# A change to a kernel

A Trainium2 kernel in raw Bass for eight cores. Each change is traced through the code before it is run; then its result is given, and at the end why.

## The inputs

From the reference program:

~~~python
kernel_name = 'mk_seq_preln_d1_jaxref_1024_4bc8af'
~~~

The reference program's inputs, by name, type and shape, before any split over the cores:

~~~text
L0_attn_x: float32 [4, 4096, 1024]
L0_attn_Wq: float32 [1024, 1024]
L0_attn_bq: float32 [1024]
L0_attn_Wk: float32 [1024, 1024]
L0_attn_bk: float32 [1024]
L0_attn_Wv: float32 [1024, 1024]
L0_attn_bv: float32 [1024]
L0_attn_Wo: float32 [1024, 1024]
L0_attn_bo: float32 [1024]
L0_ffn_wqkv: float32 [2, 1024, 1536]
L0_ffn_q_scale: float32 [2, 64]
L0_ffn_k_scale: float32 [2, 64]
L0_ffn_wo: float32 [2, 512, 1024]
L0_ffn_ln_g: float32 [2, 1024]
L0_ffn_ln_b: float32 [2, 1024]
L0_ffn_w1: float32 [2, 1024, 5460]
L0_ffn_b1: float32 [2, 5460]
L0_ffn_w2: float32 [2, 2730, 1024]
L0_ffn_b2: float32 [2, 1024]
~~~

## The kernel

This version passes the check below. Parts that the changes do not touch are left out, as marked.

~~~python
import numpy as np
import ml_dtypes
import contextlib
import dataclasses
import concourse.bass as bass
import concourse.mybir as mybir
from concourse.bass_utils import run_bass_kernel_spmd
from concourse.alu_op_type import AluOpType as OP
F32 = mybir.dt.float32
BF16 = mybir.dt.bfloat16
I32 = mybir.dt.int32
AF = mybir.ActivationFunctionType
AX = mybir.AxisListType.X
bfloat16 = ml_dtypes.bfloat16
B, T, DIM = 4, 4096, 1024
HEADS, HD = 8, 64
HID = 2730
NJ = 22
NEG = -30000.0
TINY = 1e-24
EPS = 1e-5
WIN = 2816
U0 = 508
NOWN = WIN - U0
HALF0 = 2308
NWT = WIN // 128
NXT = 32
GW = 384
NG = 6
RING = 1152
RW1 = 5
OTW = 392
T0 = (-508, 1280)
def kcol(u):
    return (u - 128) % RING
def vslot(u):
    return ((u - 128) % RING) // 128
# ... lines 38 to 70 left out
KVG = [KvGroup(0, 0, 128, 0, 0), KvGroup(0, 128, 384, 4, 0)]
# ... lines 72 to 75 left out
TILES = []
# ... lines 77 to 83 left out
NT = len(TILES)
GT = [[k for k in range(NT) if TILES[k].l == f // NG and TILES[k].g == f % NG] for f in range(2 * NG)]
GN = [sum(TILES[k].m for k in ks) for ks in GT]
def kv_jobs(kg):
    G = KVG[kg]
    return [(1, p) for p in range(4)] + ([(0, p) for p in range(4)] if G.qn else [])
QK0, V0 = [0], [0]
# ... lines 91 to 98 left out
class Order:
    def __init__(self):
        self.steps, self.by, self.turn, self.count = [], {}, dict(a=0, t=0, v=0, b0=0, b1=0), {}
    def put(self, kind, **at):
# ... lines 103 to 105 left out
        holds = {"x": ("t" if s.i % 2 == 0 else "v",) if s.i < NWT else (), "f_tr": ("t",), "f_k": ("a",),
                 "f_v": ("a",), "f_r": ("a",), "f_a": ("a",), "f_b": ("a",), "os": ("a",), "ot": ("t",),
                 "ox2": ("b0", "b1"), "oy": ("v",), "kq": ("a",), "kn": ("v",),
                 "kr": ("t", "v") if s.n == QK0[s.g] else ("v",), "vp": ("a",), "S": ("a",),
                 "T": ("t",), "A": ("v",) if s.h == 0 else (), "wo": ("a",), "l2": ("a",), "w1": ("b0", "b1"),
                 "w2": ("b0",) if s.h == 0 else ("b1",), "xt": ("a",), "wx": ("a",)}.get(kind, ())
        if kind == "A" and s.h > 0:
            s.v = self.turn["v"] - 1
# ... lines 114 to 173 left out
def kv_groups_of(f):
    return [0, 1, 2] if f == 0 else [8, 9] if f == 6 else [f + 2] if f < 6 else [f + 3]
# ... lines 176 to 228 left out
def b_part(f):
    l, nxt = f // NG, f + 1
    lo, hi = (W2N0[f], W2N0[f + 1]) if f >= 0 else (0, 0)
    units = [(k, h) for k in GT[nxt] for h in range(HEADS)] if nxt < 2 * NG else []
    slots = len(units) + 3 if units else 2 * (hi - lo)
    parts = [(n, j) for n in range(lo, hi) for j in range(NJ)]
    out, first, later, at_part, started = [], {}, {}, 0, []
    if 0 <= nxt + 1 < 2 * NG:
        out.append(("kvl", dict(g=kv_groups_of(nxt + 1)[0])))
    def ffn(upto):
        nonlocal at_part
        while at_part < upto:
            n, j0 = parts[at_part]
            j1 = min(NJ, j0 + upto - at_part)
            if j0 == 0:
                if lo + 4 <= n + 3 < hi and not (n + 3 == hi - 1 and units):
                    out.append(("rl", dict(i=n + 3)))
                if n + 1 < hi:
                    out.append(("ra", dict(i=n + 1)))
                if n + 2 < hi and l:
                    out.append(("rx", dict(i=n + 2)))
                out.append(("w2", dict(l=l, g=f, i=n, h=W2N[n][2], j0=j0, j1=j1)))
            else:
                out.append(("wp", dict(l=l, i=n, h=W2N[n][2], j0=j0, j1=j1)))
            if j1 == NJ:
                out.append(("we", dict(l=l, i=n)))
                out.append(("st", dict(l=l, i=n)))
                if l == 0:
                    started.append(n)
            at_part += j1 - j0
    if nxt == 0:
        out.append(("xl", dict(i=0)))
    for k in range(slots):
        goal, half = len(parts) * (k + 1) // slots, len(parts) * (2 * k + 1) // (2 * slots)
        if 0 <= f < NG and k in (2, 10, 18) and 3 * f + k // 8 < 16:
            q = 3 * f + k // 8
            out.append(("w1c", dict(l=1, i=q)) if q < 8 else ("w2c", dict(l=1, i=q - 8)))
        if 0 <= k - 3 < len(units):
            out.append(("C", dict(i=units[k - 3][0], h=units[k - 3][1])))
        if 0 <= k - 2 < len(units):
            out.append(("N", dict(i=units[k - 2][0], h=units[k - 2][1])))
        if k < len(units):
            out.append(("S", dict(i=units[k][0], h=units[k][1])))
        ffn(half)
        out += first.get(k, [])
        if started and started[0] < parts[min(at_part, len(parts) - 1)][0]:
            n = started.pop(0)
            out.append(("xc", dict(i=n)))
            later.setdefault(min(k + 1, slots - 1), []).append(("xt", dict(i=n)))
        if 0 <= k - 3 < len(units):
            out.append(("A", dict(i=units[k - 3][0], h=units[k - 3][1])))
        if 0 <= k - 2 < len(units):
            out.append(("T", dict(i=units[k - 2][0], h=units[k - 2][1])))
        ffn(goal)
        if 0 <= k - 3 < len(units):
            at, h = units[k - 3]
            if h == HEADS - 1:
                out.append(("ov", dict(i=at)))
                if at == GT[nxt][-1]:
                    out.append(("wo", dict(i=at)))
# ... lines 289 to 303 left out
        for kind, at in piece:
# ... lines 305 to 309 left out
    for kind, at in part:
# ... lines 311 to 317 left out
        for kind, at in a_part(f, left):
            o.put(kind, **at)
        part, left = b_part(f)
        for kind, at in part:
# ... lines 322 to 324 left out
ORDER = whole_order()
STEPS, BY = ORDER.steps, ORDER.by
def key_pieces(tile):
    out, p, n = [], 0, 128 * tile.nk
    while p < n:
        w = min(n - p, RING - kcol(tile.k0 + p), 512 - p if p < 512 else n - p)
        out.append((p, kcol(tile.k0 + p), w))
        p += w
    return out
def mask_pieces(tile):
    if tile.mask == 4:
        return [(0, 128), (512, 128)]
    n = 128 * tile.nk
    return [(p, min(512, n - p)) for p in range(0, n, 512)]
def x2_no(i):
    return 16 * len([k for k in range(3, i + 1) if k % 8 == i % 8])
def xf_no(i):
    return 16 * len([k for k in range(3, i + 1) if k % 3 == i % 3])
def xin_no(i):
    return 16 * sum(3 if TILES[k].m == 4 else 2 for k in range(i % 2, i + 1, 2))
def v_last(l, g):
    of = [BY["vp", n].a for n in range(V0[KV0[l] + g + 1])]
    return [max(a for a in of if a % 2 == q) // 2 + 1 for q in range(2)]
def av_done(u):
    if u % HEADS == HEADS - 1:
        return 1, BY["A", u].v + 1
    return 0, 7 * (u // HEADS) + u % HEADS + 1
def _rotary_tables(t_abs):
    half = np.arange(0, HD, 2, dtype=np.float64)
    inv_freq = 1.0 / 10000.0 ** (half / HD)
    tt = t_abs.astype(np.float64)
    fr = tt[:, None] * inv_freq[None, :]
    base = (half + 0.4 * HD) / (1.4 * HD)
    power = (tt - T // 2) / 256.0
    sc = base[None, :] ** power[:, None]
    dup = lambda a: np.concatenate([a, a], axis=1)
    cos, sin, sc = dup(np.cos(fr)), dup(np.sin(fr)), dup(sc)
    sign = np.where(np.arange(HD) < 32, -1.0, 1.0)[None, :]
    tabs = [8.0 * cos * sc, 8.0 * sin * sc * sign, cos / sc, sin / sc * sign]
    return np.stack([np.tile(a.T, (2, 1)) for a in tabs], axis=1).astype(bfloat16)
def _masks(t0):
    r, c = np.arange(128)[:, None], np.arange(640)[None, :]
    out = []
    for i in range(5):
        bad = (c < r) | (c > r + 512) | (t0 + 128 * i + c < 0)
        out.append(np.where(bad, NEG, 0.0))
    q, k = U0 + np.arange(4)[:, None], 384 + np.arange(128)[None, :]
    mini = np.where((k > q) | (t0 + k < 0), NEG, 0.0)
    out[4] = np.concatenate([out[4][:, 0:128], out[4][:, 512:640]], axis=1)
    return np.concatenate(out, axis=1).astype(bfloat16), mini.astype(bfloat16)
# ... lines 375 to 378 left out
    rows = np.zeros((NWT, 3, 16, 64), np.float32)
    for i in range(NWT):
        lo = t0 + 128 * i
        ca, cb = (lo + ra) // 64, (lo + rb) // 64
        top = (lo + 127) // 64
        rows[i, 0] = np.where(c > top, NEG, 0.0)
# ... lines 385 to 396 left out
def _summary_columns(tok):
    out = np.zeros((NXT * 128, 64), np.float32)
    for r in range(NXT * 128):
        t = tok[r]
        if t == 0:
            out[r, 0] = 1.0
        elif 0 < t <= 4032:
            out[r, (t + 63) // 64] = 1.0 / 64
    return out.reshape(NXT, 128, 64).transpose(1, 0, 2).reshape(128, NXT * 64).astype(bfloat16)
def _prep_core(inp, b, s):
# ... lines 407 to 414 left out
    left, rows = _outer_mask_rows(t0)
# ... lines 416 to 421 left out
        for hh in range(2):
# ... lines 423 to 445 left out
    for l in range(2):
# ... lines 447 to 449 left out
        d[f"qk{l}"] = np.ascontiguousarray(np.stack(
            [np.tile(np.asarray(inp[n][l]), 2) for n in ("L0_ffn_q_scale", "L0_ffn_k_scale")], axis=1))
        d[f"lgb{l}"] = np.concatenate([cols(inp["L0_ffn_ln_g"][l]), cols(inp["L0_ffn_ln_b"][l])], axis=1)
        w1, b1 = np.asarray(inp["L0_ffn_w1"][l]), np.asarray(inp["L0_ffn_b1"][l])
# ... lines 454 to 465 left out
def build_program():
    nc = bass.Bass("TRN2", target_bir_lowering=False)
    es = contextlib.ExitStack()
    def din(name, shape, dt=F32):
        return nc.dram_tensor(name, list(shape), dt, kind="ExternalInput").ap()
# ... lines 471 to 495 left out
    out_d = nc.dram_tensor("out", [NOWN, DIM], F32, kind="ExternalOutput").ap()
    def dsp(name, shape, dt=F32):
        return nc.dram_tensor(name, list(shape), dt, kind="Internal").ap()
# ... lines 499 to 505 left out
    def sem(name):
        return es.enter_context(nc.semaphore(name))
    with es:
        def sbt(name, shape, dt, at=es):
            return at.enter_context(nc.sbuf_tensor(name, list(shape), dt))[:]
        ident = sbt("identb", [128, 128], BF16)
# ... lines 512 to 521 left out
        b1 = [sbt(f"b1b{l}", [128, 44], F32) for l in range(2)]
        sta = sbt("sta", [128, 16], F32)
        bst = sbt("bst", [128, 24], F32)
        phc = sbt("phc", [128, 1], F32)
        wqkv = sbt("wqkvb", [128, 12288], BF16)
        wo = sbt("wob", [128, 4096], BF16)
# ... lines 528 to 558 left out
        kr = sbt("kring", [128, 4 * RING], BF16)
        vr = sbt("vring", [128, 9 * 512], BF16)
        qb = sbt("qb", [128, 4 * 388], BF16)
        rot = sbt("rotb", [128, 4 * GW], BF16)
        xTb = sbt("xTb", [128, 8 * GW], BF16)
        sq = [sbt(f"sq{i}", [128, GW], BF16) for i in range(2)]
        raw = [sbt(f"raw{i}", [128, GW], BF16) for i in range(2)]
        rhl = sbt("rhl", [48, GW], BF16)
        t2 = [sbt(f"t2{i}", [128, GW], BF16) for i in range(2)]
        nx, ny = (sbt(nm, [48, GW], F32) for nm in ("nx", "ny"))
        prs = sbt("pr", [128, 1920], BF16)
        pr = [prs[:, 640 * i:640 * i + 640] for i in range(3)]
        na, nb = (prs.bitcast(F32)[0:48, GW * i:GW * i + GW] for i in range(2))
        pT = [sbt(f"pT{i}", [128, 640], BF16) for i in range(2)]
        ng = sbt("ng", [128, 12], F32)
        oT = sbt("oT", [128, 4 * OTW], BF16)
        xin = [sbt(f"xin{i}", [128, DIM], F32) for i in range(2)]
# ... lines 576 to 586 left out
        pg = es.enter_context(nc.psum_tensor("pg", [128, 1024], F32))[:]
        pa = [es.enter_context(nc.psum_tensor(f"pa{i}", [128, 1024], F32))[:] for i in range(2)]
        ptb = es.enter_context(nc.psum_tensor("pt", [128, 1024], BF16))[:]
        pv = es.enter_context(nc.psum_tensor("pv", [128, 512], F32))[:]
        ptf, pvb = ptb.bitcast(F32), pv.bitcast(BF16)
        pab = [pa[i].bitcast(BF16) for i in range(2)]
        full_a, free_a = [sem("full_a0"), sem("full_a1")], [sem("free_a0"), sem("free_a1")]
        full_t, free_t = sem("full_t"), sem("free_t")
        full_v, free_v = sem("full_v"), sem("free_v")
# ... lines 596 to 625 left out
        s_ph, s_hT = sem("phase"), sem("hT_half")
        s_kd, s_kx = sem("k_rotated"), sem("k_roots")
        s_mx, s_nrm, s_av = sem("s_max"), sem("s_norm"), sem("av_done")
        s_lst, s_lln, s_lrs, s_lap = (sem(nm) for nm in ("h_stat", "h_ln", "h_rstd", "h_apply"))
        s_rad0, s_rad, s_xc = sem("rs_b2"), sem("rs_add"), sem("x1_cast")
        def slot_a(a):
            return pa[a % 2], a // 2
        N_C0, N_C1 = 2, 17
        def mask_of(tile, p, w):
            if tile.mask == 5:
                return minit[0:4, p:p + w]
            lo = 640 * tile.mask + (tile.mc + p if tile.mask < 4 else p // 4)
            return maskt[:, lo:lo + w]
        def own(u):
            return u - U0
        def sync_program(sy):
            sy.dma_start(out=ident, in_=ident_d).then_inc(s_c0, 16)
            sy.dma_start(out=xr[0], in_=xs_d[0]).then_inc(s_x[0], 16)
            sy.dma_start(out=ind, in_=ind_d).then_inc(s_c0, 16)
            for s in STEPS:
# ... lines 646 to 694 left out
                elif k == "kvl":
                    G = KVG[s.g]
# ... lines 697 to 716 left out
                elif k == "xl":
                    X = TILES[i]
# ... lines 719 to 733 left out
                    else:
                        sy.dma_start(out=xin[i % 2][:, 512:1024], in_=src[r0 - 1:r0 + 127, 512:1024]
                                     ).then_inc(s_xin[i % 2], 16)
                elif k == "xtl":
                    if l == 1:
                        w = W2OF[NT // 2 - 1, 1]
                        sy.wait_ge(s_rst[w % 4], 16 * (w // 4 + 1))
                        sy.wait_ge(s_rad, W2N0[2 * NG - 1])
                        sy.wait_ge(s_tail, 16)
                    src = xf_d if l == 0 else x1_d
                    sy.dma_start(out=xtl, in_=src[NOWN - 1:NOWN, 512:1024]).then_inc(s_xtl, 16)
                elif k == "w2ld" and l == 1:
                    sy.wait_ge(full_b[1], BY["w2", W2N0[NG] - 1].b1 + 1)
                    sy.wait_ge(s_w2c, 128)
                    for c in range(2):
# ... lines 749 to 751 left out
                elif k == "rl":
                    f, at, hf = W2N[i]
                    X = TILES[at]
# ... lines 755 to 767 left out
                elif k == "rx":
                    f, at, hf = W2N[i]
                    X = TILES[at]
# ... lines 771 to 776 left out
        def gpsimd_program(gp):
            gp.memset(eps, EPS)
            gp.memset(tiny, TINY).then_inc(s_init, 1)
            for s in STEPS:
# ... lines 781 to 790 left out
                elif k == "ph":
# ... lines 792 to 794 left out
                        gp.wait_ge(s_xfs[q % 3], xf_no(q))
                    for q in range(2):
                        gp.wait_ge(s_xts[q], 16 * (NWT // 2))
                    gp.memset(phc, 0.0).then_inc(s_ph, 1)
                elif k == "wqld":
                    if l == 0:
                        gp.wait_ge(s_pi, NXT)
                        gp.dma_start(out=wo.rearrange("p (c f) -> p c f", c=4), in_=wo_d[0]).then_inc(s_wo, 16)
                        gp.wait_ge(s_xn, NXT)
                    else:
# ... lines 805 to 807 left out
                elif k == "wold":
                    old = BY["wx", 0].a
                    gp.wait_ge(full_a[old % 2], old // 2 + 1)
                    gp.dma_start(out=wo.rearrange("p (c f) -> p c f", c=4), in_=wo_d[1]).then_inc(s_wo, 16)
                elif k == "w2ld" and l == 0:
                    for c in range(2):
                        gp.dma_start(out=w2s[:, 11 * DIM * c:11 * DIM * (c + 1)].rearrange("p (c f) -> p c f", c=11),
                                     in_=w2_d[l][:, 11 * c:11 * c + 11, :]).then_inc(s_w2, 16)
                elif k == "w1c":
                    j0, j1 = 3 * i, min(3 * i + 3, NJ)
                    gp.dma_start(out=w1b_d[l][j0:j1], in_=w1_d[l][j0:j1]).then_inc(s_w1c[i] if l == 0 else s_w1c1, 16)
                elif k == "w2c":
                    j0, j1 = 3 * i, min(3 * i + 3, NJ)
# ... lines 821 to 840 left out
                elif k == "wm":
                    X, W = TILES[i], BY["wo", i]
# ... lines 843 to 866 left out
                elif k == "st":
                    f, at, hf = W2N[i]
                    X, W = TILES[at], BY["w2", i]
# ... lines 870 to 873 left out
                elif k == "xt":
                    f, at, hf = W2N[i]
                    X = TILES[at]
# ... lines 877 to 883 left out
        def tensor_program(t):
            t.wait_ge(s_c0, 16 * N_C0)
            for s in STEPS:
# ... lines 887 to 986 left out
                elif k == "kq":
                    G = KVG[s.g]
# ... lines 989 to 998 left out
                elif k == "kr":
                    J, G = BY["kq", n], KVG[s.g]
# ... lines 1001 to 1007 left out
                    if last:
                        mm.then_inc(full_t, 1)
                    t.wait_ge(free_v, s.v)
                    t.matmul(pv[:, 0:w], swapm, raw[n % 2][:, 0:w], start=True, stop=True).then_inc(full_v, 1)
                elif k == "kn":
                    G = KVG[s.g]
# ... lines 1014 to 1017 left out
                    t.matmul(pv[:, 0:w], spread[:, 128 * j:128 * j + 128], rhl[:, off:off + w], start=True,
                             stop=True).then_inc(full_v, 1)
                elif k == "vp":
                    t.wait_ge(s_xT, 32 * (s.g + 1))
# ... lines 1022 to 1025 left out
                                      wqkv[:, 1536 * c + 1024:1536 * c + 1536], start=(c == 0), stop=(c == 7))
                    mm.then_inc(full_a[s.a % 2], 1)
                elif k == "S":
                    X, h = TILES[i], s.h
                    ro = 64 * (h % 2)
                    if h == 0:
                        t.wait_ge(free_v, BY["kn", QK0[KV0[X.l] + X.g + 1] - 1].v + 1)
                    t.wait_ge(free_a[s.a % 2], a)
                    q0 = 388 * (h // 2) + (X.qc if X.m == 128 else 0)
                    for p, kc, w in key_pieces(X):
                        kc += RING * (h // 2)
                        t.matmul(ps[0:X.m, p:p + w], qb[ro:ro + 64, q0:q0 + X.m], kr[ro:ro + 64, kc:kc + w],
                                 start=(p % 512 == 0), stop=False, tile_position=(ro, 0))
                    for p, w in mask_pieces(X):
                        mm = t.matmul(ps[0:X.m, p:p + w], ident[0:X.m, 0:X.m], mask_of(X, p, w),
                                      start=False, stop=True)
                    mm.then_inc(full_a[s.a % 2], 1)
                elif k == "T":
                    X = TILES[i]
                    t.wait_ge(s_nrm, n + 1)
                    t.wait_ge(free_t, s.t)
                    for j in range(X.nk):
                        mm = t.transpose(ptb[:, 128 * j:128 * j + X.m], pr[n % 3][0:X.m, 128 * j:128 * j + 128],
                                         ident[0:X.m, 0:X.m])
                    mm.then_inc(full_t, 1)
                elif k == "A":
                    X, h = TILES[i], s.h
                    ro = 64 * (h % 2)
                    t.wait_ge(free_t, BY["T", n].t + 1)
                    if h == 0:
                        for q, no in enumerate(v_last(X.l, X.g)):
                            t.wait_ge(free_a[q], no)
                        t.wait_ge(free_v, s.v)
                    for j in range(X.nk):
                        v0 = 512 * vslot(X.k0 + 128 * j) + 64 * h
                        mm = t.matmul(pv[ro:ro + 64, 128 * (h // 2):128 * (h // 2) + X.m], vr[:, v0:v0 + 64],
                                      pT[n % 2][:, 128 * j:128 * j + X.m], start=(j == 0), stop=(j == X.nk - 1),
                                      tile_position=(0, ro))
                    if h == HEADS - 1:
                        mm.then_inc(full_v, 1)
                    else:
                        mm.then_inc(s_av, 1)
                elif k == "wo":
                    X, V = TILES[i], BY["A", HEADS * i]
                    t.wait_ge(free_v, V.v + 1)
                    t.wait_ge(s_wo, 16 * (X.l + 1))
                    t.wait_ge(free_a[s.a % 2], a)
# ... lines 1073 to 1086 left out
                elif k == "l2":
                    X = TILES[i]
# ... lines 1089 to 1109 left out
                elif k in ("w2", "wp"):
                    f, at, hf = W2N[i]
                    X = TILES[at]
# ... lines 1113 to 1134 left out
        def scalar_program(sc):
            def rstd(st, m, ln_sem, ln_no, done):
                sc.activation(out=st[0:m, 2:3], in_=st[0:m, 1:2], func=AF.Ln, bias=eps[0:m, :]).then_inc(ln_sem, 1)
                sc.wait_ge(ln_sem, ln_no)
                sc.activation(out=st[0:m, 3:4], in_=st[0:m, 2:3], func=AF.Exp, scale=-0.5).then_inc(done, 1)
# ... lines 1140 to 1142 left out
            for s in STEPS:
# ... lines 1144 to 1154 left out
                elif k == "xe":
                    X = BY["x", i]
# ... lines 1157 to 1180 left out
                elif k == "oe":
                    S = BY["os", i].a
# ... lines 1183 to 1199 left out
                elif k == "oy":
                    sc.wait_ge(full_v, s.v + 1)
                    if i >= 2:
                        sc.wait_ge(s_xts[i % 2], 16 * (i // 2))
                    sc.copy(out=xfT[i % 2], in_=pvb).then_inc(free_v, 1)
                elif k == "kq":
                    G = KVG[s.g]
                    w = G.wd if s.h else G.qn
                    sc.wait_ge(full_a[s.a % 2], a + 1)
                    if n >= 2:
                        sc.wait_ge(full_v, BY["kr", n - 2].v + 1)
                        sc.wait_ge(s_kd, n - 1)
                    sc.activation(out=sq[n % 2][:, 0:w], in_=ps[:, 0:w], func=AF.Square)
                    sc.activation(out=raw[n % 2][:, 0:w], in_=ps[:, 0:w], func=AF.Identity,
                                  scale=qk[G.l][:, s.h:s.h + 1]).then_inc(free_a[s.a % 2], 1)
                elif k == "vp":
                    sc.wait_ge(full_a[s.a % 2], a + 1)
                    v0 = 512 * vslot(KVG[s.g].u0 + 128 * i)
                    sc.copy(out=vr[:, v0:v0 + 512], in_=ps[:, 0:512]).then_inc(free_a[s.a % 2], 1)
                elif k == "S":
                    X = TILES[i]
                    m, w = X.m, 128 * X.nk
                    sc.wait_ge(s_mx, n + 1)
                    if n >= 3:
                        sc.wait_ge(full_t, BY["T", n - 3].t + 1)
                    sc.activation(out=pr[n % 3][0:m, 0:w], in_=ps[0:m, 0:w], func=AF.Exp,
                                  bias=ng[0:m, n % 4:n % 4 + 1],
                                  accum_out=ng[0:m, 4 + n % 4:5 + n % 4]).then_inc(free_a[s.a % 2], 1)
                elif k == "C" and n % 2 == 0:
                    X = TILES[i]
                    sc.wait_ge(full_t, BY["T", n].t + 1)
                    if n >= 2:
                        which, no = av_done(n - 2)
                        sc.wait_ge(full_v if which else s_av, no)
                    pick = lambda tt: tt.rearrange("p (j q) -> p j q", q=128)[:, 0:X.nk, 0:X.m]
                    sc.copy(out=pick(pT[0]), in_=pick(ptb)).then_inc(free_t, 1)
                elif k == "l1":
                    m = TILES[i].m
                    sc.wait_ge(s_lst, i + 1)
                    rstd(sta[:, 4 * (i % 4):4 * (i % 4) + 4], m, s_lln, i + 1, s_lrs)
                elif k == "w1":
                    w = GN[s.g]
                    sc.wait_ge(full_b[0], s.b0 + 1)
                    if n >= 2:
                        sc.wait_ge(free_b[1], BY["w1", n - 2].b1 + 1)
                    sc.activation(out=gl[n % 2][:, 0:w], in_=pg[:, 0:w], func=AF.Gelu,
                                  bias=b1[l][:, i:i + 1]).then_inc(free_b[0], 1)
                elif k == "l2":
                    X = TILES[i]
                    qc = X.qc
                    sc.wait_ge(full_a[s.a % 2], a + 1)
                    if s.g > 0:
                        sc.wait_ge(full_b[1], BY["w1", NJ * s.g - 1].b1 + 1)
                    for c in range(4, 8):
                        if c == 7:
# ... lines 1255 to 1275 left out
        def kq_home(s):
            G = KVG[s.g]
            if s.h:
                kc = RING * s.i + kcol(G.u0)
                return kr[:, kc:kc + G.wd]
            qc = 388 * s.i + (G.qc if G.qn == GW else 0)
            return qb[:, qc:qc + G.qn]
        def vector_program(v):
            def stats(first, second, st, done, m=128):
                v.bn_stats(out=bst[0:m, 0:6], in_=first)
                v.bn_stats(out=bst[0:m, 6:12], in_=second)
                v.drain()
                v.bn_aggr(out=st[0:m, 0:2], in_=bst[0:m, 0:12].rearrange("p (k s) -> p k s", k=2)).then_inc(done, 1)
# ... lines 1289 to 1292 left out
            for s in STEPS:
# ... lines 1294 to 1380 left out
                elif k == "kr":
                    J, G = BY["kq", n], KVG[s.g]
# ... lines 1383 to 1393 left out
                elif k == "kx":
# ... lines 1395 to 1406 left out
                    elif i < 4:
# ... lines 1408 to 1412 left out
                        v.scalar_tensor_tensor(out=y, in0=q, scalar=1.5, in1=y, op0=OP.add,
                                               op1=OP.mult).then_inc(s_kx, 1)
                    else:
                        v.wait_ge(s_kx, 5 * s.g + 4)
                        if s.g > 0:
                            v.wait_ge(full_v, BY["kn", QK0[s.g] - 1].v + 1)
                        v.tensor_copy(out=rhl[:, 0:w], in_=y)
                        v.drain()
                        v.tensor_tensor(out=rhl[32:48, 0:w], in0=y[32:48, :], in1=rhl[32:48, 0:w],
                                        op=OP.subtract).then_inc(s_kx, 1)
                elif k == "kn":
                    w = KVG[s.g].wd if s.h else KVG[s.g].qn
                    home = kq_home(s)
                    v.wait_ge(full_v, s.v + 1)
                    v.wait_ge(s_kd, n + 1)
                    v.tensor_tensor(out=home, in0=pv[:, 0:w], in1=home, op=OP.mult).then_inc(free_v, 1)
                elif k == "S":
                    X = TILES[i]
                    m, w = X.m, 128 * X.nk
                    v.wait_ge(full_a[s.a % 2], a + 1)
                    v.tensor_reduce(out=ng[0:m, n % 4:n % 4 + 1], in_=ps[0:m, 0:w], axis=AX, op=OP.max,
                                    negate=True).then_inc(s_mx, 1)
                elif k == "N":
                    X = TILES[i]
                    m, w = X.m, 128 * X.nk
                    rz = ng[0:m, 8 + n % 4:9 + n % 4]
                    S = BY["S", n].a
                    v.wait_ge(free_a[S % 2], S // 2 + 1)
                    v.reciprocal(out=rz, in_=ng[0:m, 4 + n % 4:5 + n % 4])
                    v.drain()
                    v.tensor_scalar(out=pr[n % 3][0:m, 0:w], in0=pr[n % 3][0:m, 0:w], scalar1=rz, scalar2=None,
                                    op0=OP.mult).then_inc(s_nrm, 1)
                elif k == "C" and n % 2 == 1:
                    X = TILES[i]
                    v.wait_ge(full_t, BY["T", n].t + 1)
                    if n >= 2:
                        which, no = av_done(n - 2)
                        v.wait_ge(full_v if which else s_av, no)
                    pick = lambda tt: tt.rearrange("p (j q) -> p j q", q=128)[:, 0:X.nk, 0:X.m]
                    v.tensor_copy(out=pick(pT[1]), in_=pick(ptb)).then_inc(free_t, 1)
                elif k == "ov":
                    X, V = TILES[i], BY["A", HEADS * i]
                    v.wait_ge(full_v, V.v + 1)
                    if n > 0:
                        old = BY["wo", n - 1].a
# ... lines 1458 to 1463 left out
                    v.tensor_copy(out=oc[:, :, 1 + X.qc:1 + X.qc + X.m],
                                  in_=pv.rearrange("p (j q) -> p j q", q=128)[:, :, 0:X.m]).then_inc(free_v, 1)
                elif k == "wm":
                    X, W = TILES[i], BY["wo", i]
# ... lines 1468 to 1472 left out
                elif k == "wx":
                    v.wait_ge(full_a[s.a % 2], a + 1)
                    v.wait_ge(s_xtl, 16 * (l + 1))
                    v.tensor_tensor(out=xtl, in0=ps[0:1, 0:512], in1=xtl, op=OP.add).then_inc(s_tw, 1)
                    v.wait_ge(s_tw, l + 1)
                    v.memset(phc, 0.0).then_inc(free_a[s.a % 2], 1)
# ... lines 1479 to 1495 left out
                elif k == "l2":
                    X = TILES[i]
# ... lines 1498 to 1528 left out
def core_slice(o, c):
    if c % 2 == 0:
        return o, c // 2, slice(0, HALF0)
    return o[HALF0 - U0 - T0[1] :], c // 2, slice(HALF0, T)
def kernel(**inputs):
    nc = build_program()
    in_maps = [_prep_core(inputs, c // 2, c % 2) for c in range(8)]
    res = run_bass_kernel_spmd(nc, in_maps, core_ids=list(range(8)))
    out = np.zeros((B, T, DIM), np.float32)
    for c in range(8):
        rows, b, place = core_slice(res.results[c]["out"], c)
        out[b, place, :] = rows
    return out
~~~

## The check

Each version is built for the chip and then run in the instruction-level simulator with its race detector on. The run must end, and the outputs must be finite and agree with the reference within bounds. A version can fail by a data race, a semaphore race, a deadlock, NaN or inf, wrong values, a read of memory that it has not written, or a refusal by the build. The simulator fills memory that was never written with NaN and refuses most reads of bytes that still belong to an earlier tile.

## Change 1, to the kernel above

~~~diff
--- before.py
+++ after.py
@@ -106,8 +106,8 @@
         holds = {"x": ("t" if s.i % 2 == 0 else "v",) if s.i < NWT else (), "f_tr": ("t",), "f_k": ("a",),
                  "f_v": ("a",), "f_r": ("a",), "f_a": ("a",), "f_b": ("a",), "os": ("a",), "ot": ("t",),
                  "ox2": ("b0", "b1"), "oy": ("v",), "kq": ("a",), "kn": ("v",),
-                 "kr": ("t", "v") if s.n == QK0[s.g] else ("v",), "vp": ("a",), "S": ("a",),
-                 "T": ("t",), "A": ("v",) if s.h == 0 else (), "wo": ("a",), "l2": ("a",), "w1": ("b0", "b1"),
+                 "kr": ("t", "v") if s.n == QK0[s.g] else ("v",), "vp": ("a",), "S": ("a", "a"),
+                 "A": ("v",) if s.h == 0 else (), "wo": ("a",), "l2": ("a",), "w1": ("b0", "b1"),
                  "w2": ("b0",) if s.h == 0 else ("b1",), "xt": ("a",), "wx": ("a",)}.get(kind, ())
         if kind == "A" and s.h > 0:
             s.v = self.turn["v"] - 1
@@ -229,7 +229,7 @@
 def b_part(f):
     l, nxt = f // NG, f + 1
     lo, hi = (W2N0[f], W2N0[f + 1]) if f >= 0 else (0, 0)
-    units = [(k, h) for k in GT[nxt] for h in range(HEADS)] if nxt < 2 * NG else []
+    units = [(k, h) for k in GT[nxt] for h in range(4)] if nxt < 2 * NG else []
     slots = len(units) + 3 if units else 2 * (hi - lo)
     parts = [(n, j) for n in range(lo, hi) for j in range(NJ)]
     out, first, later, at_part, started = [], {}, {}, 0, []
@@ -241,8 +241,6 @@
             n, j0 = parts[at_part]
             j1 = min(NJ, j0 + upto - at_part)
             if j0 == 0:
-                if lo + 4 <= n + 3 < hi and not (n + 3 == hi - 1 and units):
-                    out.append(("rl", dict(i=n + 3)))
                 if n + 1 < hi:
                     out.append(("ra", dict(i=n + 1)))
                 if n + 2 < hi and l:
@@ -250,6 +248,8 @@
                 out.append(("w2", dict(l=l, g=f, i=n, h=W2N[n][2], j0=j0, j1=j1)))
             else:
                 out.append(("wp", dict(l=l, i=n, h=W2N[n][2], j0=j0, j1=j1)))
+            if j0 < 12 <= j1 and lo + 4 <= n + 3 < hi and not (n + 3 == hi - 1 and units):
+                out.append(("rl", dict(i=n + 3)))
             if j1 == NJ:
                 out.append(("we", dict(l=l, i=n)))
                 out.append(("st", dict(l=l, i=n)))
@@ -260,29 +260,25 @@
         out.append(("xl", dict(i=0)))
     for k in range(slots):
         goal, half = len(parts) * (k + 1) // slots, len(parts) * (2 * k + 1) // (2 * slots)
-        if 0 <= f < NG and k in (2, 10, 18) and 3 * f + k // 8 < 16:
-            q = 3 * f + k // 8
+        if 0 <= f < NG and k in (1, 5, 9) and 3 * f + k // 4 < 16:
+            q = 3 * f + k // 4
             out.append(("w1c", dict(l=1, i=q)) if q < 8 else ("w2c", dict(l=1, i=q - 8)))
-        if 0 <= k - 3 < len(units):
-            out.append(("C", dict(i=units[k - 3][0], h=units[k - 3][1])))
-        if 0 <= k - 2 < len(units):
-            out.append(("N", dict(i=units[k - 2][0], h=units[k - 2][1])))
+        if 0 <= k - 1 < len(units):
+            out += [(kind, dict(i=units[k - 1][0], h=units[k - 1][1])) for kind in ("N", "T")]
         if k < len(units):
             out.append(("S", dict(i=units[k][0], h=units[k][1])))
+        if 0 <= k - 3 < len(units):
+            out.append(("A", dict(i=units[k - 3][0], h=units[k - 3][1])))
         ffn(half)
         out += first.get(k, [])
         if started and started[0] < parts[min(at_part, len(parts) - 1)][0]:
             n = started.pop(0)
             out.append(("xc", dict(i=n)))
             later.setdefault(min(k + 1, slots - 1), []).append(("xt", dict(i=n)))
-        if 0 <= k - 3 < len(units):
-            out.append(("A", dict(i=units[k - 3][0], h=units[k - 3][1])))
-        if 0 <= k - 2 < len(units):
-            out.append(("T", dict(i=units[k - 2][0], h=units[k - 2][1])))
         ffn(goal)
         if 0 <= k - 3 < len(units):
             at, h = units[k - 3]
-            if h == HEADS - 1:
+            if h == 3:
                 out.append(("ov", dict(i=at)))
                 if at == GT[nxt][-1]:
                     out.append(("wo", dict(i=at)))
@@ -345,10 +341,12 @@
 def v_last(l, g):
     of = [BY["vp", n].a for n in range(V0[KV0[l] + g + 1])]
     return [max(a for a in of if a % 2 == q) // 2 + 1 for q in range(2)]
-def av_done(u):
-    if u % HEADS == HEADS - 1:
-        return 1, BY["A", u].v + 1
-    return 0, 7 * (u // HEADS) + u % HEADS + 1
+def av_done(n):
+    if n % 4 == 3:
+        return 1, BY["A", n].v + 1
+    return 0, 3 * (n // 4) + n % 4 + 1
+def pair_turns(n):
+    return BY["S", n].a - 1, BY["S", n].a
 def _rotary_tables(t_abs):
     half = np.arange(0, HD, 2, dtype=np.float64)
     inv_freq = 1.0 / 10000.0 ** (half / HD)
@@ -561,15 +559,15 @@
         qb = sbt("qb", [128, 4 * 388], BF16)
         rot = sbt("rotb", [128, 4 * GW], BF16)
         xTb = sbt("xTb", [128, 8 * GW], BF16)
-        sq = [sbt(f"sq{i}", [128, GW], BF16) for i in range(2)]
-        raw = [sbt(f"raw{i}", [128, GW], BF16) for i in range(2)]
-        rhl = sbt("rhl", [48, GW], BF16)
-        t2 = [sbt(f"t2{i}", [128, GW], BF16) for i in range(2)]
-        nx, ny = (sbt(nm, [48, GW], F32) for nm in ("nx", "ny"))
-        prs = sbt("pr", [128, 1920], BF16)
-        pr = [prs[:, 640 * i:640 * i + 640] for i in range(3)]
-        na, nb = (prs.bitcast(F32)[0:48, GW * i:GW * i + GW] for i in range(2))
-        pT = [sbt(f"pT{i}", [128, 640], BF16) for i in range(2)]
+        prs = sbt("pr", [128, 3 * 1280], BF16)
+        pTs = sbt("pT", [128, 2 * 1280], BF16)
+        pr = [prs[:, 1280 * i:1280 * i + 1280] for i in range(3)]
+        pT = [pTs[:, 1280 * i:1280 * i + 1280] for i in range(2)]
+        nx, ny, na, nb = (prs.bitcast(F32)[0:48, GW * i:GW * i + GW] for i in range(4))
+        t2 = [prs[:, 3072 + GW * i:3072 + GW * i + GW] for i in range(2)]
+        sq = [pTs[:, GW * i:GW * i + GW] for i in range(2)]
+        raw = [pTs[:, 768 + GW * i:768 + GW * i + GW] for i in range(2)]
+        rhl = pTs[0:48, 1536:1536 + GW]
         ng = sbt("ng", [128, 12], F32)
         oT = sbt("oT", [128, 4 * OTW], BF16)
         xin = [sbt(f"xin{i}", [128, DIM], F32) for i in range(2)]
@@ -626,6 +624,7 @@
         s_ph, s_hT = sem("phase"), sem("hT_half")
         s_kd, s_kx = sem("k_rotated"), sem("k_roots")
         s_mx, s_nrm, s_av = sem("s_max"), sem("s_norm"), sem("av_done")
+        s_pT = [sem(f"pT_in{i}") for i in range(3)]
         s_lst, s_lln, s_lrs, s_lap = (sem(nm) for nm in ("h_stat", "h_ln", "h_rstd", "h_apply"))
         s_rad0, s_rad, s_xc = sem("rs_b2"), sem("rs_add"), sem("x1_cast")
         def slot_a(a):
@@ -734,6 +733,15 @@
                     else:
                         sy.dma_start(out=xin[i % 2][:, 512:1024], in_=src[r0 - 1:r0 + 127, 512:1024]
                                      ).then_inc(s_xin[i % 2], 16)
+                elif k == "T":
+                    X = TILES[i]
+                    rows, c = max(X.m, 16), 2 * X.nk
+                    sy.wait_ge(s_nrm, n + 1)
+                    if n >= 2:
+                        which, no = av_done(n - 2)
+                        sy.wait_ge(full_v if which else s_av, no)
+                    sy.dma_start_transpose(out=pT[n % 2].rearrange("p (c q) -> p c q", q=128)[:, 0:c, 0:rows],
+                                           in_=pr[n % 3][0:rows, 0:128 * c]).then_inc(s_pT[n % 3], 16)
                 elif k == "xtl":
                     if l == 1:
                         w = W2OF[NT // 2 - 1, 1]
@@ -795,7 +803,7 @@
                         gp.wait_ge(s_xfs[q % 3], xf_no(q))
                     for q in range(2):
                         gp.wait_ge(s_xts[q], 16 * (NWT // 2))
-                    gp.memset(phc, 0.0).then_inc(s_ph, 1)
+                    gp.memset(prs[0:16, :], 0.0).then_inc(s_ph, 1)
                 elif k == "wqld":
                     if l == 0:
                         gp.wait_ge(s_pi, NXT)
@@ -1026,47 +1034,43 @@
                                       wqkv[:, 1536 * c + 1024:1536 * c + 1536], start=(c == 0), stop=(c == 7))
                     mm.then_inc(full_a[s.a % 2], 1)
                 elif k == "S":
-                    X, h = TILES[i], s.h
-                    ro = 64 * (h % 2)
-                    if h == 0:
+                    X = TILES[i]
+                    if s.h == 0:
                         t.wait_ge(free_v, BY["kn", QK0[KV0[X.l] + X.g + 1] - 1].v + 1)
-                    t.wait_ge(free_a[s.a % 2], a)
-                    q0 = 388 * (h // 2) + (X.qc if X.m == 128 else 0)
+                    turns = pair_turns(n)
+                    for turn in turns:
+                        t.wait_ge(free_a[turn % 2], turn // 2)
+                    q0 = 388 * s.h + (X.qc if X.m == 128 else 0)
                     for p, kc, w in key_pieces(X):
-                        kc += RING * (h // 2)
-                        t.matmul(ps[0:X.m, p:p + w], qb[ro:ro + 64, q0:q0 + X.m], kr[ro:ro + 64, kc:kc + w],
-                                 start=(p % 512 == 0), stop=False, tile_position=(ro, 0))
-                    for p, w in mask_pieces(X):
-                        mm = t.matmul(ps[0:X.m, p:p + w], ident[0:X.m, 0:X.m], mask_of(X, p, w),
-                                      start=False, stop=True)
-                    mm.then_inc(full_a[s.a % 2], 1)
-                elif k == "T":
+                        for ro, turn in zip((0, 64), turns):
+                            t.matmul(pa[turn % 2][0:X.m, p:p + w], qb[ro:ro + 64, q0:q0 + X.m],
+                                     kr[ro:ro + 64, RING * s.h + kc:RING * s.h + kc + w], start=(p % 512 == 0), stop=False,
+                                     tile_position=(ro, 0))
+                    for turn in turns:
+                        for p, w in mask_pieces(X):
+                            mm = t.matmul(pa[turn % 2][0:X.m, p:p + w], ident[0:X.m, 0:X.m], mask_of(X, p, w),
+                                          start=False, stop=True)
+                        mm.then_inc(full_a[turn % 2], 1)
+                elif k == "A":
                     X = TILES[i]
-                    t.wait_ge(s_nrm, n + 1)
-                    t.wait_ge(free_t, s.t)
-                    for j in range(X.nk):
-                        mm = t.transpose(ptb[:, 128 * j:128 * j + X.m], pr[n % 3][0:X.m, 128 * j:128 * j + 128],
-                                         ident[0:X.m, 0:X.m])
-                    mm.then_inc(full_t, 1)
-                elif k == "A":
-                    X, h = TILES[i], s.h
-                    ro = 64 * (h % 2)
-                    t.wait_ge(free_t, BY["T", n].t + 1)
-                    if h == 0:
+                    t.wait_ge(s_pT[n % 3], 16 * (n // 3 + 1))
+                    if s.h == 0:
                         for q, no in enumerate(v_last(X.l, X.g)):
                             t.wait_ge(free_a[q], no)
                         t.wait_ge(free_v, s.v)
                     for j in range(X.nk):
-                        v0 = 512 * vslot(X.k0 + 128 * j) + 64 * h
-                        mm = t.matmul(pv[ro:ro + 64, 128 * (h // 2):128 * (h // 2) + X.m], vr[:, v0:v0 + 64],
-                                      pT[n % 2][:, 128 * j:128 * j + X.m], start=(j == 0), stop=(j == X.nk - 1),
-                                      tile_position=(0, ro))
-                    if h == HEADS - 1:
+                        for hh in range(2):
+                            v0 = 512 * vslot(X.k0 + 128 * j) + 128 * s.h + 64 * hh
+                            c0 = 128 * (X.nk * hh + j)
+                            mm = t.matmul(pv[64 * hh:64 * hh + 64, 128 * s.h:128 * s.h + X.m], vr[:, v0:v0 + 64],
+                                          pT[n % 2][:, c0:c0 + X.m], start=(j == 0), stop=(j == X.nk - 1),
+                                          tile_position=(0, 64 * hh))
+                    if s.h == 3:
                         mm.then_inc(full_v, 1)
                     else:
                         mm.then_inc(s_av, 1)
                 elif k == "wo":
-                    X, V = TILES[i], BY["A", HEADS * i]
+                    X, V = TILES[i], BY["A", 4 * i]
                     t.wait_ge(free_v, V.v + 1)
                     t.wait_ge(s_wo, 16 * (X.l + 1))
                     t.wait_ge(free_a[s.a % 2], a)
@@ -1219,20 +1223,14 @@
                 elif k == "S":
                     X = TILES[i]
                     m, w = X.m, 128 * X.nk
-                    sc.wait_ge(s_mx, n + 1)
-                    if n >= 3:
-                        sc.wait_ge(full_t, BY["T", n - 3].t + 1)
-                    sc.activation(out=pr[n % 3][0:m, 0:w], in_=ps[0:m, 0:w], func=AF.Exp,
-                                  bias=ng[0:m, n % 4:n % 4 + 1],
-                                  accum_out=ng[0:m, 4 + n % 4:5 + n % 4]).then_inc(free_a[s.a % 2], 1)
-                elif k == "C" and n % 2 == 0:
-                    X = TILES[i]
-                    sc.wait_ge(full_t, BY["T", n].t + 1)
-                    if n >= 2:
-                        which, no = av_done(n - 2)
-                        sc.wait_ge(full_v if which else s_av, no)
-                    pick = lambda tt: tt.rearrange("p (j q) -> p j q", q=128)[:, 0:X.nk, 0:X.m]
-                    sc.copy(out=pick(pT[0]), in_=pick(ptb)).then_inc(free_t, 1)
+                    for hh, turn in enumerate(pair_turns(n)):
+                        u = 2 * n + hh
+                        sc.wait_ge(s_mx, u + 1)
+                        if n >= 3 and hh == 0:
+                            sc.wait_ge(s_pT[n % 3], 16 * (n // 3))
+                        sc.activation(out=pr[n % 3][0:m, w * hh:w * hh + w], in_=pa[turn % 2][0:m, 0:w], func=AF.Exp,
+                                      bias=ng[0:m, u % 4:u % 4 + 1],
+                                      accum_out=ng[0:m, 4 + u % 4:5 + u % 4]).then_inc(free_a[turn % 2], 1)
                 elif k == "l1":
                     m = TILES[i].m
                     sc.wait_ge(s_lst, i + 1)
@@ -1429,29 +1427,26 @@
                 elif k == "S":
                     X = TILES[i]
                     m, w = X.m, 128 * X.nk
-                    v.wait_ge(full_a[s.a % 2], a + 1)
-                    v.tensor_reduce(out=ng[0:m, n % 4:n % 4 + 1], in_=ps[0:m, 0:w], axis=AX, op=OP.max,
-                                    negate=True).then_inc(s_mx, 1)
+                    for hh, turn in enumerate(pair_turns(n)):
+                        u = 2 * n + hh
+                        v.wait_ge(full_a[turn % 2], turn // 2 + 1)
+                        v.tensor_reduce(out=ng[0:m, u % 4:u % 4 + 1], in_=pa[turn % 2][0:m, 0:w], axis=AX, op=OP.max,
+                                        negate=True).then_inc(s_mx, 1)
                 elif k == "N":
                     X = TILES[i]
                     m, w = X.m, 128 * X.nk
-                    rz = ng[0:m, 8 + n % 4:9 + n % 4]
-                    S = BY["S", n].a
-                    v.wait_ge(free_a[S % 2], S // 2 + 1)
-                    v.reciprocal(out=rz, in_=ng[0:m, 4 + n % 4:5 + n % 4])
+                    c = 2 * n % 4
+                    for turn in pair_turns(n):
+                        v.wait_ge(free_a[turn % 2], turn // 2 + 1)
+                    v.reciprocal(out=ng[0:m, 8 + c:10 + c], in_=ng[0:m, 4 + c:6 + c])
                     v.drain()
-                    v.tensor_scalar(out=pr[n % 3][0:m, 0:w], in0=pr[n % 3][0:m, 0:w], scalar1=rz, scalar2=None,
-                                    op0=OP.mult).then_inc(s_nrm, 1)
-                elif k == "C" and n % 2 == 1:
-                    X = TILES[i]
-                    v.wait_ge(full_t, BY["T", n].t + 1)
-                    if n >= 2:
-                        which, no = av_done(n - 2)
-                        v.wait_ge(full_v if which else s_av, no)
-                    pick = lambda tt: tt.rearrange("p (j q) -> p j q", q=128)[:, 0:X.nk, 0:X.m]
-                    v.tensor_copy(out=pick(pT[1]), in_=pick(ptb)).then_inc(free_t, 1)
+                    for hh in range(2):
+                        half = pr[n % 3][0:m, w * hh:w * hh + w]
+                        no = v.tensor_scalar(out=half, in0=half, scalar1=ng[0:m, 8 + c + hh:9 + c + hh], scalar2=None,
+                                             op0=OP.mult)
+                    no.then_inc(s_nrm, 1)
                 elif k == "ov":
-                    X, V = TILES[i], BY["A", HEADS * i]
+                    X, V = TILES[i], BY["A", 4 * i]
                     v.wait_ge(full_v, V.v + 1)
                     if n > 0:
                         old = BY["wo", n - 1].a
~~~

### Trace

1. The hunks in order.
 - `put`: `S` now holds `("a", "a")`, and `T` no longer holds `t`.
 - `b_part`: four units per tile (head pairs). `C` is gone, `N`/`T` come one slot after `S`, `A` three slots after it, placed before `ffn(half)`. `rl` moves to the crossing of j = 12, and `w1c`/`w2c` move to slots 1, 5, 9.
 - `av_done` is rewritten and `pair_turns` is new.
 - SBUF: `prs` [128,3840] and `pTs` [128,2560], with nx, ny, na, nb, t2, sq, raw and rhl as views.
 - Semaphores: three `s_pT`.
 - Sync: a `T` branch with `dma_start_transpose`.
 - GpSimd: the `ph` memset now writes `prs[0:16, :]`.
 - Tensor: paired `S`, paired `A`, `T` removed, `wo` index 4*i.
 - Scalar: paired Exp, `C` removed.
 - Vector: paired max, `N` on two columns, `C` removed, `ov` index 4*i.

2. Turns. The body of `put` is left out. Existing two-turn holds use different names, so the repeated name is new. If each name takes `turn` and advances it, as the use `s.v = self.turn["v"] - 1` suggests, `s.a` keeps the later turn and `pair_turns` gives (a-1, a). As an example of the counts, a pair of turns 7, 8: `pa[1]` would wait `free_a[1] >= 3`, `pa[0]` would wait `free_a[0] >= 4`. Consecutive turns always have opposite parity, so the two heads use separate pairs of banks. Each turn gets one `full_a` increment from its last mask matmul and one `free_a` from its Exp, so the counts stay exact.

3. Score matmuls. Do the row tiles 0 and 64 share a bank? The Trainium skill's PSUM page warns that two row tiles must not write one bank at once. Here `ro` 0 goes to `pa[turns[0]]` and 64 to `pa[turns[1]]`. The `start=(p % 512 == 0)` clears fire once per bank, at p = 0 and p = 512. The query column `388 * s.h` and ring offset `RING * s.h` equal the old `h // 2`. No shared bank remains.

4. Value matmuls. Inside one pair, hh = 0 and 1 interleave with `start=(j == 0)` in one bank `pv`. Could the second start erase the first's bits? Outputs are partitions 0-63 and 64-127, and the same page says groups in different quadrants of a bank are independent. Each half accumulates j = 0..nk-1 in its own two quadrants. Earlier pairs lie in other columns and are already complete, so cleared bits leave their data intact. The value column `128*s.h + 64*hh` is head 2*s.h+hh, as before, and `ov` finds the same layout.

5. Transposed layout. Exp puts head hh at `w*hh`, w = 128*nk, so block `nk*hh + j` starts at 128 times that. `A` reads `c0 = 128 * (X.nk * hh + j)`. With nk = 5 there are c = 10 blocks, 1280 columns, the full slot. `rearrange` gives 10 blocks of 128, and out [128, c, rows] matches in [rows, 128c] element by element.
 The dtype is bf16, the destination is SBUF, the queue is SP (HWDGE), rows are 128 or 16, and slot starts step by 2560 bytes. These meet the listed limits if the tensor bases are 32-byte aligned. The Trainium skill does not say how the builder treats a three-dimensional output.

6. The mini tile. With m = 4, `rows = 16` reads rows 4-15 that Exp does not write. Are those bytes ever unwritten? `gp.memset(prs[0:16, :], 0.0)` covers all three slots. Later nx/ny/na/nb writes may leave odd bit patterns there. They become columns 4-15 of each block, while `A` takes `c0:c0 + X.m`, four columns. No bad value reaches PSUM.

7. That memset may land on bytes of earlier scoped tensors. It follows the waits on `s_xfs` and both `s_xts[q] >= 16 * (NWT // 2)`, and `s_ph` fires at its completion. Final stores sit at the end of the outer chain: PE transpose, scalar copy, store. The outer lines are partly left out, but the printed waits are the same gate that opens the memory to the later phase. The old `phc` write was a carrier, and `phc` is still allocated.

8. Slot reuse, by hand.
 - n = 0..2: Exp needs no `s_pT`.
 - n = 3: Exp waits `s_pT[0] >= 16`, so T(0) has read pr[0].
 - n = 4: the same for `s_pT[1]`.
 - n = 10: slot 1, wait 48, which is T(1), T(4), T(7).
 `T(n)` waits `s_nrm >= n + 1`, incremented by the second `tensor_scalar`. VectorE is a strict FIFO queue, so the first half precedes it.
 `pT`: T(2) waits `av_done(0)` = `s_av >= 1`; T(5) waits `av_done(3)` = `full_v` of the first tile; T(6) waits `s_av >= 4`, the fourth nonfinal `A`. All are correct.
 T(n+3) cannot raise `s_pT[n%3]` while `A(n)` still waits, because T(n+3) waits for A(n+1), later in the PE stream. Each in-flight transfer therefore has its own semaphore.

9. Does the forward edge deadlock? In slot k, T(k-1) precedes A(k-3), yet waits for it on sync. PE reaches A(k-3) after S(k). S(k) needs the Exp of k-1, which needs T(k-4); A(k-3) needs T(k-3). Both are earlier on sync. Vector's N(k-1) and S(k) do not need T(k-1). At the tail, k = len: T(len-1) waits A(len-3), emitted in the same slot. The printed order has no cycle. Waits of `kvl`, `xl` and `rl` are partly left out.

10. Aliases, start of a key phase. sq/raw lie on `pTs` and t2/nx on `prs`. Scalar `kq` waits `full_a` of its matmul. Matmuls complete in program order, so earlier `A` reads are finished, and every `A` had waited for its `T`. Vector's later `kr` hangs on a PE product as well. The order within `a_part` is left out, but na/nb already shared `prs` with the attention before.

11. Aliases, end of it. `S` at h = 0 waits `free_v` of the last `kn`. That `kn` had waited `s_kd >= n + 1` and `full_v`, so raw, t2 and rhl have been read. Exp and `T` come after that. Sizes: four F32 views end at bf16 column 3072, t2 ends at 3840, rhl at 1920 of 2560. The group shrinks from 14848 to 12800 bytes per partition, so space closes.

12. Statistics. u = 2n, columns 0/1 or 2/3, and `c = 2 * n % 4` selects the same. `s_mx` rises twice per unit and Exp waits `u + 1`. Column reuse at n+2 follows N(n) in vector order, with `s_mx` carrying it to scalar.

13. Remaining places. `j0 < 12 <= j1` is true once per n, so `rl` keeps its count. `3*f + k//4` for 1, 5, 9 gives 0, 1, 2. `BY["A", 4 * i]` is the first pair of tile i. No printed line still uses `BY["T", n].t` or a `C` step.

14. Weighing. No printed line yields a fault. The riskiest new access is the SBUF-to-SBUF transpose into `pT[n % 2]`, closed by `sy.wait_ge(full_v if which else s_av, no)` before it and `t.wait_ge(s_pT[n % 3], 16 * (n // 3 + 1))` after it. What stays open is the builder's treatment of that call and the hidden sync lines. The forecast is a pass.

Verdict before the run: it passes the check (chance of passing: 70 in 100).

### Result

The version produced NaN or inf.

~~~text
NonfiniteError: pr has 5 nan elements, 0.1220703125%
~~~

## Trying a fix

The message counts 5 NaNs in `pr`; 5 / 0.001220703125 gives 4096 elements, the read `pr[n % 3][0:rows, 0:128 * c]` of a mini tile: `rows = 16`, nk = 1, c = 2, so 16 x 256. Exp writes only rows 0-3. Step 6 noticed leftovers in rows 4-15 but dismissed them because `A` skips their columns; the transpose itself reads them. `gp.memset(prs[0:16, :], 0.0)` runs once, before the key phase writes the F32 views nx, ny, na and nb over bf16 columns 0-3071. The low half of an F32 read as bf16 can be NaN. All three slots begin with such columns. The new `max(X.m, 16)` read over these new aliases set it off. Finite rows can be supplied after the key phase and before Exp. Vector's `S` fits: it has seen this product, and `s_mx` orders Exp. Tiles with m = 128 fill every row read.

~~~diff
--- before.py
+++ after.py
@@ -1431,4 +1431,7 @@
                         u = 2 * n + hh
                         v.wait_ge(full_a[turn % 2], turn // 2 + 1)
+                        if m < 16 and hh == 0:
+                            v.wait_ge(s_pT[n % 3], 16 * (n // 3))
+                            v.memset(pr[n % 3][0:16, 0:2 * w], 0.0)
                         v.tensor_reduce(out=ng[0:m, u % 4:u % 4 + 1], in_=pa[turn % 2][0:m, 0:w], axis=AX, op=OP.max,
                                         negate=True).then_inc(s_mx, 1)
~~~

Every mini unit zeroes its 16 x 256 region before the maximum signals `s_mx`; Exp then replaces rows 0-3, and the transpose reads only finite values. The added wait on `s_pT[n % 3]` protects the previous read of the slot, and T(n) can raise that semaphore only after vector's N(n). No count or space changes. T(n-3) needs only earlier vector work, so a cycle is unlikely. A race or a wrong value hidden behind the early stop is the main remaining risk. Chance of passing: 77 in 100.

The patched version passed the check.

The run confirms that rows 4-15, cleared before each mini unit's Exp, were the failing bytes; the patched version was not run on a chip. The patch makes the read finite but changes no value that `A` uses, so it only quiets the check. Vector now waits for the slot before the mini tile's maximum. The forecast's "T(n-3) needs only earlier vector work" is too narrow: from n = 5 on, `T(n-3)` also waits for `A(n-5)`, an earlier step of the PE stream. The older `gp.memset(prs[0:16, :], 0.0)` looks redundant as a clear, though it still carries `s_ph`. That the key phase fills the views after that memset rests partly on left-out lines.

## Why change 1 failed

Here the check counted NaN in the operand of `dma_start_transpose` when it was read, whether or not a product later uses it. To pass this check, padding rows that a `dma_start_transpose` reads must therefore be finite in the dtype of that read, and a clear holds only until the next writer of the bytes. Before the change the PE transpose read `pr[n % 3][0:X.m, ...]`, written rows only, so the sharing of `prs` with `na` and `nb` did no harm. Which unit n failed is not shown.

By the code only the checker objects: the garbage lands in columns 4-15 of each block, and `A` takes `c0:c0 + X.m`. The transpose only moves data. This version was not run on a chip.

The trace in hindsight. Step 6 went wrong. It saw that "Later nx/ny/na/nb writes may leave odd bit patterns there" and closed with "No bad value reaches PSUM". That is true of the result, but it assumed that NaN counts only where a product uses it. The stated check lists NaN or inf as a failure without limiting it to the outputs.

The printed `prs.bitcast(F32)[0:48, ...]`, `rows = max(X.m, 16)` and Exp's `[0:m, ...]` were enough to doubt a single memset. The patched version clears the rows again for each small unit instead.

Step 14's "No printed line yields a fault" falls with it. Step 10 used the old sharing of `prs` without noting that the read had widened.

The recounted semaphore values of steps 2, 8 and 12 and the bytes of step 11 hold.

To carry over. When a change widens a read to a minimum row count over a buffer also viewed in another dtype, list the last writer of each padding row after any one-time clear. Ask whether those bits are finite in the reader's dtype, even if the result is never used.
